# A change to a kernel

A Trainium2 kernel in raw Bass. Each change is traced through the code before it is run; then its result is given, and at the end why.

## The inputs

From the reference program:

~~~python
kernel_name = 'mk_cond_seq_d2_seqx_r8_a44a9b'
~~~

The reference program's inputs, by name, type and shape:

~~~text
x: float32 [16, 128, 128]
cond_1024: float32 [16, 128]
mask_BxS_bk1: bool [16, 128]
L0_cond_norm1_w: float32 [128]
L0_cond_film1_w: float32 [128, 256]
L0_cond_film1_b: float32 [256]
L0_cond_q_w: float32 [128, 128]
L0_cond_q_b: float32 [128]
L0_cond_k_w: float32 [128, 128]
L0_cond_k_b: float32 [128]
L0_cond_v_w: float32 [128, 128]
L0_cond_v_b: float32 [128]
L0_cond_proj_w: float32 [128, 128]
L0_cond_proj_b: float32 [128]
L0_cond_norm2_w: float32 [128]
L0_cond_film2_w: float32 [128, 256]
L0_cond_film2_b: float32 [256]
L0_cond_mlp_w1: float32 [128, 512]
L0_cond_mlp_b1: float32 [512]
L0_cond_mlp_w2: float32 [512, 128]
L0_cond_mlp_b2: float32 [128]
L1_cond_qkv_w: float32 [384, 128]
L1_cond_qkv_b: float32 [384]
L1_cond_proj_w: float32 [128, 128]
L1_cond_proj_b: float32 [128]
L1_cond_fc1_w: float32 [512, 128]
L1_cond_fc1_b: float32 [512]
L1_cond_fc2_w: float32 [128, 512]
L1_cond_fc2_b: float32 [128]
L1_cond_ada_w: float32 [768, 128]
L1_cond_ada_b: float32 [768]
~~~

## The kernel

This version passes the check below. Parts that the changes do not touch are left out, as marked.

~~~python
from contextlib import ExitStack
import concourse.bass as bass
from concourse import mybir
F32 = mybir.dt.float32
F32R = mybir.dt.float32r
BF16 = mybir.dt.bfloat16
I32 = mybir.dt.int32
ALU = mybir.AluOpType
ACT = mybir.ActivationFunctionType
AX = mybir.AxisListType
B, N, C = 16, 128, 128
H, HD = 16, 8
F = 4 * C
FC = F // C
G = 4
EPS = 1e-6
MASKED = -1e9
MASK_ROW, MAX_ROW = 1, 2
TILE = 32
LEAD = 7
_W = [("cond", B), ("film1", 2 * C), ("film2", 2 * C), ("cols0", 16), ("q", C), ("k", C), ("vt", C),
      ("proj", C), ("x_end", 0), ("mlp1", F), ("mlp2", F), ("m_end", 0), ("ada", 6 * C),
      ("cols1", 16), ("q1", C), ("k1", C), ("v1", C), ("proj1", C), ("fc1", F), ("fc2", F)]
W_AT, _n = {}, 0
for _name, _size in _W:
    W_AT[_name] = _n
    _n += _size
W_ALL = _n
_R = [("proj_b", C), ("mlp_b2", C), ("proj1_b", C), ("fc2_b", C), ("gate_b", 2 * C)]
# ... lines 30 to 33 left out
R_ALL = _n
def build(nc, x, weights, rows, mask, gates, out):
    with ExitStack() as ctx:
        def sb(name, shape, dt=F32):
            return ctx.enter_context(nc.sbuf_tensor(name, shape, dt))
        def sem(name):
            return ctx.enter_context(nc.semaphore(name))
        W = sb("W", [128, W_ALL])
        R = sb("R", [128, R_ALL])
        xs = sb("xs", [N, B, C])
        xb = sb("xb", [N, B, C])
        agg = sb("agg", [N, G, 2])
        mean = sb("mean", [N, 2, B])
# ... lines 47 to 60 left out
        pT0 = [sb(f"apT{u}", [N, G, N]) for u in range(2)]
        amax = sb("amax", [N, 2, G])
        aden = sb("aden", [N, 2, G])
        arden = sb("arden", [N, 2, G])
        wvp = sb("wvp", [C, C])
        bias_a = sb("bias_a", [N, C])
        bcol = sb("bcol", [C, N])
        hid = [sb(f"hid{u}", [128, FC, G, N]) for u in range(2)]
        gmul = [sb(f"gmul{u}", [N, G, C]) for u in range(2)]
        cond_e = sb("cond_e", [C, B])
        cond_s = sb("cond_s", [C, B])
        cond_r = sb("cond_r", [C, B])
        silu = sb("silu", [C, B])
        gate_rows = sb("gate_rows", [B, 2, C])
        gate = sb("gate", [N, B, 2, C])
        pbias1 = sb("pbias1", [N, C])
        bcol1 = sb("bcol1", [C, N])
        gtmp = sb("gtmp", [N, G, C])
        dtmp = gtmp[:, 2:4]
        mask_i = gate[:, 0:B // 2].rearrange("n b g c -> n (b g c)").bitcast(I32)
        mask_b = sb("mask_b", [128, B, N], BF16)
        mask_ri = sb("mask_ri", [B, N], I32)
        aug = sb("aug", [B, 3, N])
        aug_rows = nc.dram_tensor("aug_rows", (3, B, N), F32, kind="Internal").ap()
        spare = sb("spare", [N, 1])
        xc = [sb(f"xc{u}", [N, C]) for u in range(4)]
        hc = [sb(f"hc{u}", [C, G, N]) for u in range(2)]
        q_sb, k_sb = pT0
        q_pad = sb("q_pad", [128, 4, B, N])
        k_pad = sb("k_pad", [128, 4, B, N])
        vx = [sb(f"vx{u}", [N, G, 8 * 64]) for u in range(2)]
        nm = [sb(f"nm{u}", [N, 16]) for u in range(2)]
        nmT = [sb(f"nmT{u}", [16, N]) for u in range(2)]
        pT = [shared[:, 4 * u:4 * u + 4] for u in range(2)]
        oT = [sb(f"oT{u}", [128, 2, N]) for u in range(2)]
        rden = [sb(f"rden{u}", [N, 16]) for u in range(2)]
        on = [sb(f"on{u}", [N, 16, HD]) for u in range(2)]
        onT = [sb(f"onT{u}", [C, N]) for u in range(2)]
        attn = [sb(f"attn{u}", [N, C]) for u in range(2)]
        gated = [sb(f"gated{u}", [N, C]) for u in range(2)]
        ps = ctx.enter_context(nc.psum_tensor("ps", [128, 8, 512], F32))
        def bank(i):
            return ps[:, i, :].rearrange("p (g n) -> p g n", g=G)
        def w(name, size=C, at=0):
            a = W_AT[name] + at
            return W[:, a:a + size]
        def row(name, size=C, at=0):
            a = R_AT[name] + at
            return R[:, a:a + size]
        def col(name, j):
            return w(name, 1, j)
        COL = {"q_b": 0, "k_b": 1, "v_b": 2, "n1": 3, "n2": 4, "film1": 5, "film2": 7, "mlp_b1": 9}
        COL1 = {"ada": 0, "v_b": 6, "fc1": 7, "q_b": 11, "k_b": 12}
        names = """x_in0 x_in1 x_in2 x_in3 w_film w_attn0 w_ada w_mlp0 w_block1 rows_in mask_in mask_rin gate_out gate_in y_out
            ident_ok half_ok spare_ok stats_ok film_mm a_hd pb_mm gate_mm film_one film_ok silu_e silu_one silu_ok
            ada_mm ada_ok gate_ok  wvp_mm wvp_ok bias_ok bcol_ok pbias_ok pad_zero aug_ok aug_out aug_in maskb_ok c_vinit
            a_pow a_xn a_xn0 a_xb a_T a_h a_Q a_K a_V a_qT a_kT a_v a_S a_max a_exp a_PT a_pT a_PV a_rden a_res
            b_pow b_xn b_xb b_T b_h b_M1 b_gelu b_M2 b_res
            c_pow c_xb c_gp c_xc c_Tx c_h c_Q c_K c_V c_q c_k c_v c_qs c_ks
            c_S c_max c_NT c_nm c_nms0 c_nms1 c_T c_exp c_PV c_oT c_T2 c_rden c_on c_T3 c_onT c_pr c_at c_ga c_res c_st
            d_pow d_xn d_xb d_T d_h d_M1 d_gelu d_raw d_g0 d_M2 d_gm d_gp d_res""".split()
        s = {n: sem(n) for n in names}
        PER_GROUP = 2 * G + 2
        def stats_end(k, g):
            return PER_GROUP * (G * k + g + 1)
        UP = (2, 0, 1, 3)
        RAW = 3
        K_BANK = (7, 6, 6, 6)
        V_BANK = (4, 6, 6, 6)
        NT_BANK = {1: 6}
        block = ctx.enter_context(nc.Block())
        @block.sync
        def _(sp):
            sp.dma_start(xs[:, 0:G], x[:, 0:G]).then_inc(s["x_in0"], 16)
            for n, (a, b) in enumerate((("q", "x_end"), ("ada", "q1"), ("mlp1", "m_end"), ("q1", None))):
                a, b = W_AT[a], W_AT[b] if b else W_ALL
                sp.dma_start(W[:, a:b], weights[:, a:b]).then_inc(s[("w_attn0", "w_ada", "w_mlp0", "w_block1")[n]], 16)
                if n == 0:
                    for g in range(1, 4):
                        sp.dma_start(xs[:, G * g:G * g + G], x[:, G * g:G * g + G]).then_inc(s[f"x_in{g}"], 16)
            sp.wait_ge(s["pad_zero"], 4)
            sp.wait_ge(s["aug_ok"], 3)
            sp.dma_start(aug_rows.rearrange("k b n -> b k n"), aug[:]).then_inc(s["aug_out"], 16)
            sp.wait_ge(s["aug_out"], 16)
            for k, (to, at) in enumerate(((q_pad, MASK_ROW), (k_pad, MASK_ROW), (k_pad, MAX_ROW))):
                sp.dma_start(to[at:128:TILE].rearrange("r t b n -> r t (b n)"),
                             aug_rows[k].rearrange("b n -> (b n)").partition_broadcast(4).unsqueeze(1)
                             .broadcast_to((4, 4, B * N))).then_inc(s["aug_in"], 16)
            sp.wait_ge(s["gate_ok"], 1)
            sp.dma_start(gates, gate_rows[:].rearrange("b g c -> b (g c)")).then_inc(s["gate_out"], 16)
            sp.wait_ge(s["gate_out"], 16)
            sp.wait_ge(s["maskb_ok"], 1)
            sp.dma_start(gate[:], gates.rearrange("b f -> (b f)").partition_broadcast(128)).then_inc(s["gate_in"], 16)
            def spread(to, of, g, signal):
                sp.dma_start(to[0:128:TILE // HD, :, G * g:G * g + G], of[:]).then_inc(s[signal], 16)
            def spread_q(g):
                sp.wait_ge(s["c_q"], g + 1)
                spread(q_pad, q_sb, g, "c_qs")
            def spread_k(g):
                sp.wait_ge(s["c_k"], g + 1)
                spread(k_pad, k_sb, g, "c_ks")
            def shift(b):
                sp.wait_ge(s["c_nm"], b + 1)
                sp.dma_start(q_pad[MAX_ROW:128:TILE, :, b], nmT[b % 2][:]).then_inc(s["c_nms" + "01"[b % 2]], 16)
            spread_q(0)
            spread_k(0)
            for b in range(B):
                shift(b)
                if b + G < B and b % G == 0:
                    spread_q(b // G + 1)
                if b == 2 or G < b < B - G and b % G == 1:
                    spread_k(b // G + 1)
            for n, (b, size) in enumerate(((0, G), (G, G), (2 * G, G), (3 * G, 2), (3 * G + 2, 1), (3 * G + 3, 1))):
                sp.wait_ge(s["d_res"], n + 1)
                sp.dma_start(out[:, b:b + size], xs[:, b:b + size]).then_inc(s["y_out"], 16)
            sp.wait_ge(s["y_out"], 6 * 16)
        @block.tensor
        def _(pe):
            mm = nc.tensor.matmul
            def transposes(dst, src, signal, far=None):
                for j in range(G):
                    if far is not None and j == G // 2:
                        dst = far
                    ins = nc.tensor.transpose(dst[:, j], src[:, j], ident[:])
                ins.then_inc(signal, 1)
            def a_norm(g):
                pe.wait_ge(s["a_xn"], g + 1)
                if g == 0:
                    pe.wait_ge(s["a_xn0"], 1)
                transposes(bank(0), xn[g % 2], s["a_T"], bank(4 + 3 * g) if g < 2 else None)
            def a_qk(g, n):
                if n == 0:
                    pe.wait_ge(s["a_h"], g + 1)
                    if g < 2:
                        pe.wait_ge(s["a_hd"], g + 1)
                mm(ps[:, 1 + n, :], w("qk"[n]), hT[g % 2][:], start=True, stop=True).then_inc(s[("a_Q", "a_K")[n]], 1)
            def a_value(g):
                pe.wait_ge(s["wvp_ok"], 1)
                for j in range(G):
                    ins = mm(bank(3)[:, j], hT[g % 2][:, j], wvp[:], start=True, stop=True, skip_group_check=True)
                ins.then_inc(s["a_V"], 1)
            def a_scores(g):
                u = g % 2
                pe.wait_ge(s["a_qT"], g + 1)
                pe.wait_ge(s["a_kT"], g + 1)
                for j in range(G):
                    ins = mm(bank(4 + 3 * u)[:, j], qT[u][:, j], kT[u][:, j], start=True, stop=True, skip_group_check=True)
                ins.then_inc(s["a_S"], 1)
                pe.wait_ge(s["a_v"], g + 1)
            def a_turn(g):
                pe.wait_ge(s["a_exp"], G * (g + 1))
                transposes(bank(5), p0[g % 2], s["a_PT"])
            def a_weighted(g):
                pe.wait_ge(s["a_pT"], g + 1)
                if g:
                    pe.wait_ge(s["a_res"], G * g)
                for j in range(G):
                    ins = mm(bank(6)[:, j], pT0[g % 2][:, j], v0[g % 2][:, j], start=True, stop=True, skip_group_check=True)
                ins.then_inc(s["a_PV"], 1)
            def m_norm(p, g, t_bank):
                pe.wait_ge(s[p + "xn"], g + 1)
                if g:
                    pe.wait_ge(s[p + "h"], g)
                transposes(bank(t_bank), xn[g % 2], s[p + "T"])
            def m_up(p, g, w1, h_bank, chunks=range(FC), some=slice(None)):
                for f in chunks[some]:
                    if f == chunks[0]:
                        pe.wait_ge(s[p + "h"], g + 1)
                    if p == "b_" and g:
                        pe.wait_ge(s["b_gelu"], FC * (g - 1) + chunks.index(f) + 1)
                    if p == "d_" and g == 1 and f == RAW:
                        pe.wait_ge(s["d_g0"], 1)
                    if p == "d_" and g > 1:
                        pe.wait_ge(s["d_gelu"], FC * (g - 2) + chunks.index(f) + 1)
                    mm(ps[:, h_bank + f, :], w(w1, C, C * f), hT[g % 2][:], start=True, stop=True).then_inc(s[p + "M1"], 1)
            def m_down(p, g, w2, o_bank, js=range(G)):
                if p == "d_":
                    pe.wait_ge(s["d_gelu"], FC * g) if g else pe.wait_ge(s["d_g0"], 2)
                else:
                    pe.wait_ge(s["b_gelu"], FC * (g + 1))
                if p == "b_" and 0 < g < 3:
                    pe.wait_ge(s["b_res"], g)
                if p == "d_" and g > 1:
                    pe.wait_ge(s["d_gm"], g - 1)
                for j in js:
                    for f in range(FC):
                        ins = mm(bank(o_bank)[:, j], hid[g % 2][:, f, j], w(w2, C, C * f),
                                 start=(f == 0), stop=(f == FC - 1), skip_group_check=True)
                    if j == G - 1 or (p == "d_" and (j == G // 2 - 1 or g == 3 and j == 2)):
                        ins.then_inc(s[p + "M2"], 1)
            def turn_x(b):
                pe.wait_ge(s["c_xc"], b + 1)
                nc.tensor.transpose(ps[:, 6, N * (b % G):N * (b % G) + N], xc[b % 4][:], ident[:]).then_inc(s["c_Tx"], 1)
            def project_q(g):
                pe.wait_ge(s["c_h"], G * (g + 1))
                mm(ps[:, 6, :], w("q1"), hc[g % 2][:], start=True, stop=True).then_inc(s["c_Q"], 1)
            def project_k(g):
                mm(ps[:, K_BANK[g], :], w("k1"), hc[g % 2][:], start=True, stop=True).then_inc(s["c_K"], 1)
            def project_v(g):
                for j in range(G):
                    ins = mm(bank(V_BANK[g])[:, j], hc[g % 2][:, j], w("v1"), start=True, stop=True,
                             skip_group_check=True)
                ins.then_inc(s["c_V"], 1)
            def scores(b):
                if b % G == 0:
                    pe.wait_ge(s["c_qs"], 16 * (b // G + 1))
                    pe.wait_ge(s["c_ks"], 16 * (b // G + 1))
                if b:
                    pe.wait_ge(s["c_max"], 2 * b)
                if b > 1:
                    pe.wait_ge(s["c_exp"], 2 * (b - 2) + 1)
                for t in range(4):
                    for r in range(4):
                        some = slice(TILE * r, TILE * r + TILE)
                        ins = mm(bank(r)[:, t], q_pad[some, t, b], k_pad[some, t, b], start=True, stop=True,
                                 skip_group_check=True)
                ins.then_inc(s["c_S"], 1)
            def scores_t(b):
# ... lines 279 to 288 left out
                for t in range(4):
                    for r in range(4):
                        some = slice(TILE * r, TILE * r + TILE)
                        ins = mm(bank((0, 1, 4, 5)[r])[:, t], k_pad[some, t, b], q_pad[some, t, b], start=True, stop=True,
                                 skip_group_check=True)
                ins.then_inc(s["c_T"], 1)
            def turn_maxima(b):
                pe.wait_ge(s["c_max"], 2 * b + 2)
                nc.tensor.transpose(ps[0:16, NT_BANK.get(b, 7), 3 * N:4 * N], nm[b % 2][:], ident[:]).then_inc(s["c_NT"], 1)
            def weighted(b):
                pe.wait_ge(s["c_exp"], 2 * b + 2)
                pe.wait_ge(s["c_v"], b // G + 1)
                v = vx[b // G % 2][:, b % G].rearrange("n (e j s c) -> n e j s c", e=2, j=4, s=2)
                p = pT[b % 2].rearrange("n (e s) j q -> n e j s q", e=2)
                for e in range(2):
                    for s2 in range(2):
                        for j in range(4):
                            ins = mm(ps[32 * j:32 * j + 32, 4 + e, 0:N], v[:, e, j, s2], p[:, e, j, s2],
                                     start=(s2 == 0), stop=(s2 == 1), skip_group_check=True)
                    ins.then_inc(s["c_PV"], 1)
            def back_a(b):
                pe.wait_ge(s["c_oT"], b + 1)
                if b:
                    pe.wait_ge(s["c_at"], b - 1 if b < B - 2 else b)
                    pe.wait_ge(s["c_onT"], b)
                for e in range(2):
                    ins = nc.tensor.transpose(ps[:, 7, 128 * e:128 * e + 128], oT[b % 2][:, e], ident[:])
                ins.then_inc(s["c_T2"], 1)
            def back_b(b):
                pe.wait_ge(s["c_on"], b + 1)
                nc.tensor.transpose(ps[:, 7, 2 * N:3 * N], on[b % 2][:].rearrange("n h d -> n (h d)"), ident[:]).then_inc(s["c_T3"], 1)
            def back_c(b):
                pe.wait_ge(s["c_onT"], b + 1)
                pe.wait_ge(s["c_nm"], min(b + 4, B))
                mm(ps[:, 7, 3 * N:3 * N + C], onT[b % 2][:], w("proj1"), start=True, stop=True).then_inc(s["c_pr"], 1)
            def step(b):
                scores(b)
# ... lines 326 to 352 left out
            def spin(n):
                for _ in range(n):
                    mm(ps[:, 3, 0:C], ident[:], ident[:], start=True, stop=True)
# ... lines 356 to 364 left out
            pe.wait_ge(s["w_attn0"], 16)
            mm(ps[:, 6, 0:C], w("vt"), w("proj"), start=True, stop=True).then_inc(s["wvp_mm"], 1)
            pe.wait_ge(s["bcol_ok"], 1)
            mm(ps[:, 5, 0:C], bcol[:], w("proj"), start=True, stop=True).then_inc(s["wvp_mm"], 1)
            pe.wait_ge(s["w_ada"], 16)
            pe.wait_ge(s["silu_ok"], 1)
# ... lines 371 to 406 left out
            pe.wait_ge(s["bcol_ok"], 2)
            mm(ps[:, 7, 3 * C:4 * C], bcol1[:], w("proj1"), start=True, stop=True, skip_group_check=True)\
                .then_inc(s["pb_mm"], 1)
            m_down("b_", 0, "mlp2", 5)
            m_norm("b_", 2, 4)
            m_up("b_", 1, "mlp1", 0)
# ... lines 413 to 417 left out
            m_up("b_", 2, "mlp1", 0, some=slice(2, 4))
            m_down("b_", 1, "mlp2", 5)
            project_q(0)
            pe.wait_ge(s["pbias_ok"], 1)
# ... lines 422 to 428 left out
            pe.wait_ge(s["aug_in"], 3 * 16)
            pe.wait_ge(s["b_gelu"], FC * 4)
            scores(0)
            m_down("b_", 2, "mlp2", 5)
            pe.wait_ge(s["c_k"], 1)
            turn_maxima(0)
# ... lines 435 to 437 left out
            pe.wait_ge(s["c_nm"], 1)
            m_down("b_", 3, "mlp2", 7, (0, 1))
            scores_t(0)
            m_down("b_", 3, "mlp2", 7, (2, 3))
            pe.wait_ge(s["c_q"], 2)
            turn_maxima(1)
# ... lines 444 to 464 left out
            def raw_up(f):
                mm(ps[:, 6, :], w("fc1", C, C * f), hT[0][:], start=True, stop=True).then_inc(s["d_M1"], 1)
            for b in range(G, B):
                step(b)
                if b == B - 5:
                    pe.wait_ge(s["c_v"], B // G)
                    m_norm("d_", 0, 6)
                if b == B - 4:
                    pe.wait_ge(s["d_h"], 1)
                    raw_up(0)
                if b == B - 3:
                    pe.wait_ge(s["d_raw"], 1)
                    raw_up(1)
                if b == B - 2:
                    pe.wait_ge(s["d_raw"], 2)
                    m_norm("d_", 1, 6)
                if b == B - 1:
                    pe.wait_ge(s["d_h"], 2)
                    raw_up(2)
            pe.wait_ge(s["c_max"], 2 * B)
            mm(ps[:, RAW, :], w("fc1", C, C * RAW), hT[0][:], start=True, stop=True).then_inc(s["d_M1"], 1)
            back_b(B - 3)
            back_c(B - 4)
            weighted(B - 2)
            back_c(B - 3)
            scores_t(B - 1)
            back_a(B - 2)
            m_up("d_", 1, "fc1", 0, UP, slice(0, 1))
            pe.wait_ge(s["c_exp"], 2 * B - 1)
            m_up("d_", 1, "fc1", 0, UP, slice(1, 3))
            back_b(B - 2)
            weighted(B - 1)
            back_c(B - 2)
            pe.wait_ge(s["d_raw"], 3)
            m_norm("d_", 2, 6)
            back_a(B - 1)
            m_up("d_", 1, "fc1", 0, UP, slice(3, 4))
            back_b(B - 1)
            m_down("d_", 0, "fc2", 5, (0,))
            back_c(B - 1)
            m_down("d_", 0, "fc2", 5, (1, 2, 3))
            m_up("d_", 2, "fc1", 0, UP)
            m_norm("d_", 3, 6)
            pe.wait_ge(s["c_at"], B)
            m_down("d_", 1, "fc2", 7)
            m_up("d_", 3, "fc1", 0, UP)
            m_down("d_", 2, "fc2", 5)
            m_down("d_", 3, "fc2", 7, range(2))
            m_down("d_", 3, "fc2", 6, (2,))
            pe.wait_ge(s["d_gm"], 3)
            m_down("d_", 3, "fc2", 5, (3,))
        @block.scalar
        def _(act):
            a = nc.scalar.activation
            act.dma_start(W[:, 0:W_AT["q"]], weights[:, 0:W_AT["q"]]).then_inc(s["w_film"], 16)
            act.wait_ge(s["spare_ok"], 1)
            a(q_pad[:, 2].rearrange("p b n -> p (b n)"), spare[:].broadcast_to((N, B * N)), ACT.Copy)
            act.wait_ge(s["w_film"], 16)
            act.dma_start(R[:, :], rows.partition_broadcast(128)).then_inc(s["rows_in"], 16)
            a(cond_e[:], w("cond", B), ACT.Exp, scale=-1.0).then_inc(s["silu_e"], 1)
            a(q_pad[:, 3].rearrange("p b n -> p (b n)"), spare[:].broadcast_to((N, B * N)), ACT.Copy)\
                .then_inc(s["pad_zero"], 1)
            act.dma_start(mask_i, mask.rearrange("b n -> (b n)").partition_broadcast(128)).then_inc(s["mask_in"], 16)
            act.dma_start(mask_ri[:], mask).then_inc(s["mask_rin"], 16)
            def affine(p, g, k, src, js=range(G)):
                act.wait_ge(s[p + "T"], g + 1)
                for j in js:
                    b = G * g + j
                    ins = a(hT[g % 2][:, j], src[:, j], ACT.Identity, bias=shift[:, k, b:b + 1],
                            scale=scale[:, k, b:b + 1])
                if G - 1 in js or p == "a_":
                    ins.then_inc(s[p + "h"], 1)
            def a_kv(g):
                act.wait_ge(s["a_K"], g + 1)
                a(kT[g % 2][:], bank(2), ACT.Identity, bias=col("cols0", COL["k_b"])).then_inc(s["a_kT"], 1)
                act.wait_ge(s["a_V"], g + 1)
                a(v0[g % 2][:], bank(3), ACT.Copy).then_inc(s["a_v"], 1)
            def a_exp(g):
                u = g % 2
                act.wait_ge(s["a_max"], g + 1)
                for j in range(G):
                    a(p0[u][:, j], bank(4 + 3 * u)[:, j], ACT.Exp, bias=amax[:, u, j:j + 1],
                      accum_out=aden[:, u, j:j + 1]).then_inc(s["a_exp"], 1)
            act.wait_ge(s["film_ok"], 2)
# ... lines 549 to 554 left out
            for g in range(1, 4):
# ... lines 556 to 560 left out
                a_exp(g)
            def gelus(p, g, func, bcols, bat, h_bank, chunks=range(FC), some=slice(None)):
                for f in chunks[some]:
                    act.wait_ge(s[p + "M1"], FC * g + chunks.index(f) + 1)
                    if g > 1:
                        act.wait_ge(s[p + "M2"], (g - 1) * (2 if p == "d_" else 1))
                    a(hid[g % 2][:, f], bank(h_bank + f), func, bias=col(bcols, bat + f)).then_inc(s[p + "gelu"], 1)
            gelus("b_", 0, ACT.Gelu, "cols0", COL["mlp_b1"], 0)
            affine("b_", 1, 1, bank(4))
# ... lines 570 to 573 left out
            def front_h(b):
                act.wait_ge(s["c_Tx"], {0: G, G: LEAD + 1, LEAD + 1: LEAD + 3}.get(b, b + 1))
                act.wait_ge(s["ada_ok"], 1)
                a(hc[b // G % 2][:, b % G], bank(6)[:, b % G], ACT.Identity, bias=shift[:, 2, b:b + 1],
                  scale=scale[:, 2, b:b + 1]).then_inc(s["c_h"], 1)
            def front_k(g):
                act.wait_ge(s["c_K"], g + 1)
                if g:
                    act.wait_ge(s["c_ks"], 16 * g)
                a(k_sb[:], bank(K_BANK[g]), ACT.Identity, bias=col("cols1", COL1["k_b"])).then_inc(s["c_k"], 1)
            def front_v(g):
                act.wait_ge(s["c_V"], g + 1)
                v = ps[:, V_BANK[g], :].rearrange("n (a k d) -> n a k d", k=2, d=HD)
                slots = vx[g % 2][:].rearrange("n b (a z) -> n (b a) z", z=64)
                for k in range(2):
                    ins = a(slots[:, :, 48 * k:48 * k + HD], v[:, :, k], ACT.Copy)
                ins.then_inc(s["c_v"], 1)
            def weights_of(b, e):
                act.wait_ge(s["c_T"], b + 1)
                a(pT[b % 2][:, 2 * e:2 * e + 2], ps[:, 4 * e:4 * e + 2, :].rearrange("n r (t q) -> n r t q", t=4),
                  ACT.Exp, scale=HD ** -0.5).then_inc(s["c_exp"], 1)
            def turned_o(b):
                act.wait_ge(s["c_T3"], b + 1)
                if b:
                    act.wait_ge(s["c_pr"], b)
                a(onT[b % 2][:], ps[:, 7, 2 * N:3 * N], ACT.Copy).then_inc(s["c_onT"], 1)
            def back_o(b):
                for e in range(2):
                    act.wait_ge(s["c_PV"], 2 * b + e + 1)
                    ins = a(oT[b % 2][:, e], ps[:, 4 + e, 0:N], ACT.Copy)
                ins.then_inc(s["c_oT"], 1)
            def projected(b):
                act.wait_ge(s["c_pr"], b + 1)
                if b > 1:
                    act.wait_ge(s["c_ga"], b - 1)
                a(attn[b % 2][:], ps[:, 7, 3 * N:3 * N + C], ACT.Copy).then_inc(s["c_at"], 1)
            def step(b):
# ... lines 611 to 616 left out
                if b in (B - 4, B - 1):
                    affine("d_", (b - (B - 4)) // 3, 3, bank(6), (0, 1, 2))
                if b in (B - 3, B - 2):
                    raw(b - (B - 3))
# ... lines 621 to 634 left out
            def raw(f):
                act.wait_ge(s["d_M1"], f + 1)
                a(hid[0][:, f], bank(6), ACT.Identity, bias=col("cols1", COL1["fc1"] + f)).then_inc(s["d_raw"], 1)
            gelu = ACT.Gelu_apprx_tanh
            def d_gelus(g, some=slice(None)):
                gelus("d_", g, gelu, "cols1", COL1["fc1"], 0, UP, some)
# ... lines 641 to 660 left out
            a(spare[:], spare[:], gelu)
            act.wait_ge(s["d_M1"], FC)
            a(hid[0][:, RAW], bank(RAW), gelu, bias=col("cols1", COL1["fc1"] + RAW)).then_inc(s["d_g0"], 1)
            act.wait_ge(s["d_raw"], RAW)
            a(hid[0][:, 0:RAW], hid[0][:, 0:RAW], gelu).then_inc(s["d_g0"], 1)
            d_gelus(1)
            affine("d_", 2, 3, bank(6))
# ... lines 668 to 671 left out
        def _(dve):
# ... lines 673 to 677 left out
            def row_sums(k, g):
                base = stats_end(k, g) - PER_GROUP
                if base:
                    dve.wait_ge(s["stats_ok"], base)
                for j in range(G):
                    v.bn_stats(bn[:, j], xs[:, G * g + j]).then_inc(s["stats_ok"], 1)
            def statistics(k, g, rows=True):
                ok = s["stats_ok"]
                base = stats_end(k, g) - PER_GROUP
# ... lines 687 to 693 left out
                if k < 2:
                    v.tensor_tensor(mean_sq[:], agg[:, :, 0], agg[:, :, 0], ALU.mult).then_inc(ok, 1)
                    dve.wait_ge(ok, base + 2 * G + 1)
                    v.scalar_tensor_tensor(out=ve, in0=agg[:, :, 1], scalar=EPS, in1=mean_sq[:], op0=ALU.add, op1=ALU.add)\
                        .then_inc(ok, 1)
                else:
                    v.tensor_copy(mean[:, 0, G * g:G * g + G], agg[:, :, 0]).then_inc(ok, 1)
                    v.tensor_scalar(ve, agg[:, :, 1], EPS, None, ALU.add).then_inc(ok, 1)
            def d_norm(g, js=range(G)):
                dve.wait_ge(s["d_pow"], g + 1)
                if g > 1:
                    dve.wait_ge(s["d_T"], g - 1)
                for j in js:
                    b = G * g + j
                    ins = v.tensor_scalar(xn[g % 2][:, j], xs[:, b], mean[:, 1, b:b + 1], rstd[:, 3, b:b + 1],
                                          ALU.subtract, ALU.mult)
                if G - 1 in js:
                    ins.then_inc(s["d_xn"], 1)
            dve.wait_ge(s["x_in0"], 16)
            statistics(0, 0)
            dve.wait_ge(s["film_mm"], 1)
            for k, c in enumerate(("film1", "film2")):
                v.tensor_scalar(scale[:, k, :], ps[:, 7, 2 * B * k:2 * B * k + B], col("cols0", COL[c]), 1.0,
                                ALU.add, ALU.add).then_inc(s["film_one"], 1)
                v.tensor_scalar(shift[:, k, :], ps[:, 7, 2 * B * k + B:2 * B * k + 2 * B],
                                col("cols0", COL[c] + 1), None, ALU.add).then_inc(s["film_one"], 1)
            dve.wait_ge(s["film_one"], 4)
            for k, n in enumerate(("n1", "n2")):
                v.tensor_scalar(scale[:, k, :], scale[:, k, :], col("cols0", COL[n]), None, ALU.mult)\
                    .then_inc(s["film_ok"], 1)
            dve.wait_ge(s["silu_e"], 1)
            v.tensor_scalar(cond_s[:], cond_e[:], 1.0, None, ALU.add).then_inc(s["silu_one"], 1)
            dve.wait_ge(s["silu_one"], 1)
            v.reciprocal(cond_r[:], cond_s[:]).then_inc(s["silu_one"], 1)
            dve.wait_ge(s["silu_one"], 2)
            v.tensor_tensor(silu[:], w("cond", B), cond_r[:], ALU.mult).then_inc(s["silu_ok"], 1)
            dve.wait_ge(s["a_pow"], 1)
            for b in (2, 3):
                ins = v.tensor_scalar(xn[0][:, b], xs[:, b], rstd[:, 0, b:b + 1], None, ALU.mult)
            ins.then_inc(s["a_xn0"], 1)
            def a_q(g):
                dve.wait_ge(s["a_Q"], g + 1)
                v.tensor_scalar(qT[g % 2][:], bank(1), col("cols0", COL["q_b"]), C ** -0.5, ALU.add, ALU.mult)\
                    .then_inc(s["a_qT"], 1)
            def a_max(g):
                u = g % 2
                dve.wait_ge(s["a_S"], g + 1)
                v.tensor_reduce(amax[:, u, :], bank(4 + 3 * u), AX.X, ALU.max, negate=True).then_inc(s["a_max"], 1)
            def a_turn(g):
                dve.wait_ge(s["a_PT"], g + 1)
                v.tensor_copy(pT0[g % 2][:], bank(5)).then_inc(s["a_pT"], 1)
            def a_residual(g):
                u = g % 2
                dve.wait_ge(s["a_exp"], G * (g + 1))
                v.reciprocal(arden[:, u, :], aden[:, u, :]).then_inc(s["a_rden"], 1)
                dve.wait_ge(s["a_rden"], g + 1)
                dve.wait_ge(s["a_xb"], g + 1)
                dve.wait_ge(s["a_PV"], g + 1)
                for j in range(G):
                    b = G * g + j
                    v.scalar_tensor_tensor(out=xs[:, b], in0=bank(6)[:, j], scalar=arden[:, u, j:j + 1], in1=xb[:, b],
                                           op0=ALU.mult, op1=ALU.add).then_inc(s["a_res"], 1)
            def a_affine(g):
                dve.wait_ge(s["film_ok"], 2)
                dve.wait_ge(s["a_T"], g + 1)
                for j in (2, 3):
                    b = G * g + j
                    ins = v.tensor_scalar(hT[g][:, j], bank(4 + 3 * g)[:, j], scale[:, 0, b:b + 1], shift[:, 0, b:b + 1],
                                          ALU.mult, ALU.add)
                ins.then_inc(s["a_hd"], 1)
# ... lines 764 to 775 left out
            dve.wait_ge(s["rows_in"], 16)
            v.tensor_tensor(bias_a[:], ps[:, 5, 0:C], row("proj_b"), ALU.add).then_inc(s["bias_ok"], 1)
            dve.wait_ge(s["x_in2"], 16)
            statistics(0, 2)
# ... lines 780 to 784 left out
            v.tensor_tensor(gate_rows[:].rearrange("b g c -> b (g c)"), ps[0:B, 6, 2 * C:4 * C], row("gate_b", 2 * C)[0:B, :],
                            ALU.add).then_inc(s["gate_ok"], 1)
            for g in range(4):
                if g < 3:
# ... lines 789 to 799 left out
            def b_residual(g):
                b = G * g
                dve.wait_ge(s["b_M2"], g + 1)
                dve.wait_ge(s["b_xb"], g + 1)
                v.tensor_tensor(xs[:, b:b + G], bank(5 if g < 3 else 7), xb[:, b:b + G], ALU.add).then_inc(s["b_res"], 1)
                dve.wait_ge(s["b_res"], g + 1)
            def d_residual(g, j, n):
                b = G * g + j
                piece = max(j - 1, 0)
                dve.wait_ge(s["d_M2"], 2 * g + (2 if n == G else 1 + piece))
                rows = slice(j, j + n)
                o = bank({2: 6, 3: 5}.get(j, (5, 7)[g % 2]))[:, rows]
                v.tensor_tensor(gmul[g % 2][:, rows], o, gate[:, b:b + n, 1, :], ALU.mult).then_inc(s["d_gm"], 1)
                dve.wait_ge(s["d_gm"], g + 1 + piece)
                dve.wait_ge(s["d_xb"], b + n)
                v.tensor_tensor(xs[:, b:b + n], gmul[g % 2][:, rows], xb[:, b:b + n], ALU.add).then_inc(s["d_res"], 1)
            dve.wait_ge(s["pb_mm"], 1)
            v.tensor_tensor(pbias1[:], ps[:, 7, 3 * C:4 * C], row("proj1_b"), ALU.add).then_inc(s["pbias_ok"], 1)
            def front_x(b):
                dve.wait_ge(s["c_pow"], b // G + 1)
                if b > 3:
                    dve.wait_ge(s["c_Tx"], b - 3)
                v.tensor_scalar(xc[b % 4][:], xs[:, b], mean[:, 0, b:b + 1], rstd[:, 2, b:b + 1], ALU.subtract, ALU.mult)\
                    .then_inc(s["c_xc"], 1)
            def front_q(g):
                dve.wait_ge(s["c_Q"], g + 1)
                dve.wait_ge(s["maskb_ok"], 1)
                if g:
                    dve.wait_ge(s["c_qs"], 16 * g)
                v.scalar_tensor_tensor(out=q_sb[:], in0=bank(6), scalar=col("cols1", COL1["q_b"]),
                                       in1=mask_b[:, G * g:G * g + G], op0=ALU.add, op1=ALU.mult).then_inc(s["c_q"], 1)
            def maxima(b):
                dve.wait_ge(s["c_S"], b + 1)
                for e in range(2):
                    v.tensor_reduce(nm[b % 2][:, 8 * e:8 * e + 8],
                                    ps[:, 2 * e:2 * e + 2, :].rearrange("n r (t k) -> n (r t) k", t=4), AX.X, ALU.max,
                                    negate=True).then_inc(s["c_max"], 1)
            def turned_max(b):
                dve.wait_ge(s["c_NT"], b + 1)
                v.tensor_copy(nmT[b % 2][:], ps[0:16, NT_BANK.get(b, 7), 3 * N:4 * N]).then_inc(s["c_nm"], 1)
            def normalise(b):
                o = ps[:, 7, 0:256].rearrange("n (h z) -> n h z", z=16)
                dve.wait_ge(s["c_T2"], b + 1)
                v.reciprocal(rden[b % 2][:], o[:, :, HD]).then_inc(s["c_rden"], 1)
                dve.wait_ge(s["c_rden"], b + 1)
                v.tensor_tensor(on[b % 2][:], o[:, :, 0:HD], rden[b % 2][:].unsqueeze(2).broadcast_to((N, 16, HD)), ALU.mult)\
                    .then_inc(s["c_on"], 1)
            def next_statistics(b):
                dve.wait_ge(s["c_res"], b + 1)
                v.bn_stats(bn_c[:], xs[:, b]).then_inc(s["c_st"], 1)
                dve.wait_ge(s["c_st"], 4 * b + 1)
                v.bn_aggr(agg_c[:], bn_c[:]).then_inc(s["c_st"], 1)
                dve.wait_ge(s["c_st"], 4 * b + 2)
                v.tensor_scalar(var_eps[:, 3, b:b + 1], agg_c[:, 1:2], EPS, None, ALU.add).then_inc(s["c_st"], 1)
                v.tensor_copy(mean[:, 1, b:b + 1], agg_c[:, 0:1]).then_inc(s["c_st"], 1)
            def step(b):
                maxima(b)
                if b in (9, 10):
                    d_norm(0, (0, 1) if b == 9 else (2, 3))
                if b == B - 3:
                    d_norm(1)
                turned_max(b)
                normalise(b - 2)
                if b % G == 0 and b // G + 1 < B // G:
                    front_q(b // G + 1)
                if 0 <= b - 5:
                    next_statistics(b - 5)
            def turned_o(b):
                dve.wait_ge(s["c_T3"], b + 1)
                v.tensor_copy(onT[b % 2][:], ps[:, 7, 2 * N:3 * N]).then_inc(s["c_onT"], 1)
            def back_o(b):
                for e in range(2):
                    dve.wait_ge(s["c_PV"], 2 * b + e + 1)
                    ins = v.tensor_copy(oT[b % 2][:, e], ps[:, 4 + e, 0:N])
                ins.then_inc(s["c_oT"], 1)
            def projected(b):
                dve.wait_ge(s["c_pr"], b + 1)
                dve.wait_ge(s["c_ga"], b - 1)
                v.tensor_copy(attn[b % 2][:], ps[:, 7, 3 * N:3 * N + C]).then_inc(s["c_at"], 1)
# ... lines 879 to 885 left out
            for b in range(G, 2 * G):
                front_x(b)
            maxima(0)
            turned_max(0)
            b_residual(2)
            statistics(2, 2)
            maxima(1)
            front_q(1)
            turned_max(1)
            b_residual(3)
            for b in range(2, B):
                step(b)
                if b == 2:
                    statistics(2, 3)
            next_statistics(B - 5)
            back_o(B - 2)
            normalise(B - 2)
            next_statistics(B - 4)
            d_norm(2)
            turned_o(B - 2)
            back_o(B - 1)
            projected(B - 2)
            normalise(B - 1)
            next_statistics(B - 3)
            turned_o(B - 1)
            projected(B - 1)
            next_statistics(B - 2)
            next_statistics(B - 1)
            d_norm(3)
            for g in range(3):
                d_residual(g, 0, G)
            d_residual(3, 0, 2)
            d_residual(3, 2, 1)
            d_residual(3, 3, 1)
        @block.gpsimd
        def _(pool):
            p = nc.gpsimd
            p.memset(ident[:], 0.0).then_inc(s["ident_ok"], 1)
            pool.wait_ge(s["ident_ok"], 1)
            p.affine_select(out=ident[:], in_=ident[:], compare_op=ALU.not_equal, fill=1.0, base=0,
                            pattern=[[-1, 128]], channel_multiplier=1).then_inc(s["ident_ok"], 1)
            p.memset(aug[:, 2, :], 1.0).then_inc(s["aug_ok"], 1)
            p.memset(k_pad[:, 0:3].rearrange("p t b n -> p (t b n)"), 0.0).then_inc(s["pad_zero"], 1)
            def root(k, g, signal):
                if k < 3:
                    pool.wait_ge(s["stats_ok"], stats_end(k, g))
                else:
                    pool.wait_ge(s["c_st"], 4 * G * (g + 1))
                pool.wait_ge(s["half_ok"], 1)
                p.tensor_tensor(rstd[:, k, G * g:G * g + G], var_eps[:, k, G * g:G * g + G], half[:, 0:G], ALU.pow)\
                    .then_inc(signal, 1)
            def bias_add(g, bias, signal):
                b = G * g
                p.tensor_tensor(xb[:, b:b + G], xs[:, b:b + G], bias.unsqueeze(1).broadcast_to((N, G, C)), ALU.add)\
                    .then_inc(signal, 1)
            def norm(k, g, p_):
                root(k, g, s[p_ + "pow"])
                pool.wait_ge(s[p_ + "pow"], g + 1)
                if g > 1:
                    pool.wait_ge(s[p_ + "T"], g - 1)
                elif k == 1:
                    pool.wait_ge(s["a_T"], g + 3)
                for j in range(2 if k == 0 and g == 0 else G):
                    b = G * g + j
                    ins = p.tensor_scalar(xn[g % 2][:, j], xs[:, b], rstd[:, k, b:b + 1], 0.0, ALU.mult, ALU.add)
                ins.then_inc(s[p_ + "xn"], 1)
            norm(0, 0, "a_")
            pool.wait_ge(s["ident_ok"], 2)
            pool.wait_ge(s["w_film"], 16)
            p.tensor_scalar(bcol[:], ident[:], 0.0, col("cols0", COL["v_b"]), ALU.mult, ALU.add).then_inc(s["bcol_ok"], 1)
            norm(0, 1, "a_")
            pool.wait_ge(s["bias_ok"], 1)
            bias_add(0, bias_a[:], s["a_xb"])
            norm(0, 2, "a_")
# ... lines 960 to 962 left out
            bias_add(3, bias_a[:], s["a_xb"])
            pool.wait_ge(s["w_ada"], 16)
            p.tensor_scalar(bcol1[:], ident[:], 0.0, col("cols1", COL1["v_b"]), ALU.mult, ALU.add).then_inc(s["bcol_ok"], 1)
            pool.wait_ge(s["mask_rin"], 16)
            p.tensor_scalar(aug[:, 0, :], mask_ri[:], 1.0, 0.0, ALU.mult, ALU.add).then_inc(s["aug_ok"], 1)
            p.tensor_scalar(aug[:, 1, :], mask_ri[:], -MASKED, MASKED, ALU.mult, ALU.add).then_inc(s["aug_ok"], 1)
            for q in range(0, B, 4):
                ins = p.memset(k_pad[:, 3, q:q + 4].rearrange("p b n -> p (b n)"), 0.0)
            ins.then_inc(s["pad_zero"], 1)
            def clear_v(u):
                for b in range(G):
                    ins = p.memset(vx[u][:, b], 0.0)
                ins.then_inc(s["c_vinit"], 1)
            def next_bias(g):
                pool.wait_ge(s["a_res"], G * (g + 1))
                bias_add(g, row("mlp_b2"), s["b_xb"])
            pool.wait_ge(s["rows_in"], 16)
            clear_v(0)
            norm(1, 0, "b_")
# ... lines 982 to 984 left out
            clear_v(1)
            pool.wait_ge(s["mask_in"], 16)
            p.tensor_scalar(mask_b[:].rearrange("p b n -> p (b n)"), mask_i, 1.0, 0.0,
                            ALU.mult, ALU.add).then_inc(s["maskb_ok"], 1)
            norm(1, 3, "b_")
            next_bias(1)
            pool.wait_ge(s["c_vinit"], 2)
            for t in vx:
                for k in range(2):
# ... lines 994 to 996 left out
            def front_x(b):
                pool.wait_ge(s["c_pow"], b // G + 1)
                if b > 3:
                    pool.wait_ge(s["c_Tx"], b - 3)
                p.tensor_scalar(xc[b % 4][:], xs[:, b], mean[:, 0, b:b + 1], rstd[:, 2, b:b + 1], ALU.subtract, ALU.mult)\
                    .then_inc(s["c_xc"], 1)
            def prepare(b):
                p.tensor_tensor(gtmp[:, b % 2], gate[:, b, 0, :], pbias1[:], ALU.mult).then_inc(s["c_gp"], 1)
                pool.wait_ge(s["c_gp"], b + 1)
                p.tensor_tensor(xb[:, b], xs[:, b], gtmp[:, b % 2], ALU.add).then_inc(s["c_xb"], 1)
            def residual(b):
                pool.wait_ge(s["c_at"], b + 1)
                p.tensor_tensor(gated[b % 2][:], attn[b % 2][:], gate[:, b, 0, :], ALU.mult).then_inc(s["c_ga"], 1)
                pool.wait_ge(s["c_ga"], b + 1)
                pool.wait_ge(s["c_xb"], b + 1)
                p.tensor_tensor(xs[:, b], gated[b % 2][:], xb[:, b], ALU.add).then_inc(s["c_res"], 1)
            def d_bias(b):
                pool.wait_ge(s["c_res"], b + 1)
                if b > 1:
                    pool.wait_ge(s["d_xb"], b - 1)
                p.tensor_tensor(dtmp[:, b % 2], gate[:, b, 1, :], row("fc2_b"), ALU.mult).then_inc(s["d_gp"], 1)
                pool.wait_ge(s["d_gp"], b + 1)
                p.tensor_tensor(xb[:, b], xs[:, b], dtmp[:, b % 2], ALU.add).then_inc(s["d_xb"], 1)
            root(2, 0, s["c_pow"])
            pool.wait_ge(s["c_xc"], G)
            next_bias(2)
            next_bias(3)
            root(2, 1, s["c_pow"])
            pool.wait_ge(s["c_xc"], 2 * G)
            pool.wait_ge(s["gate_in"], 16)
            pool.wait_ge(s["pbias_ok"], 1)
            def finish_batch(b):
                if b % G == 0 and b:
                    root(3, b // G - 1, s["d_pow"])
                residual(b)
            for b in range(B):
                if b + LEAD + 1 < B:
                    if (b + LEAD + 1) % G == 0:
                        root(2, (b + LEAD + 1) // G, s["c_pow"])
                    front_x(b + LEAD + 1)
                prepare(b)
                if 0 <= b - 4:
                    finish_batch(b - 4)
                if 0 <= b - 5:
                    d_bias(b - 5)
            for b in range(B - 4, B):
                finish_batch(b)
                d_bias(b - 1)
            root(3, 3, s["d_pow"])
            d_bias(B - 1)
def kernel(**inputs):
    import numpy as np
    import concourse.bacc as bacc
    from concourse.bass_utils import run_bass_kernel_spmd
    a = {k: np.asarray(v) for k, v in inputs.items()}
    l0 = {k[8:]: v for k, v in a.items() if k.startswith("L0_cond_")}
    l1 = {k[8:]: v for k, v in a.items() if k.startswith("L1_cond_")}
    def columns(*vectors):
        cols = np.concatenate([v.reshape(-1, 128) for v in vectors]).T
        return np.concatenate([cols, np.zeros((128, 16 - cols.shape[1]), np.float32)], axis=1)
    r, d, t = np.meshgrid(np.arange(4), np.arange(HD), np.arange(4), indexing="ij")
    order = ((r // 2 * 8 + 2 * t + r % 2) * HD + d).reshape(-1)
    packed = {
        "cond": a["cond_1024"].T, "film1": l0["film1_w"], "film2": l0["film2_w"],
        "cols0": columns(l0["q_b"], l0["k_b"], l0["v_b"], l0["norm1_w"], l0["norm2_w"], l0["film1_b"],
                         l0["film2_b"], l0["mlp_b1"]),
        "q": l0["q_w"], "k": l0["k_w"], "vt": l0["v_w"].T, "proj": l0["proj_w"], "mlp1": l0["mlp_w1"],
        "mlp2": l0["mlp_w2"].reshape(FC, 128, C).transpose(1, 0, 2).reshape(128, F),
        "ada": l1["ada_w"].T,
        "cols1": columns(l1["ada_b"], l1["qkv_b"][2 * C:], l1["fc1_b"], l1["qkv_b"][order], l1["qkv_b"][C + order]),
        "q1": l1["qkv_w"][order].T, "k1": l1["qkv_w"][C + order].T, "v1": l1["qkv_w"][2 * C:].T,
        "proj1": l1["proj_w"].T, "fc1": l1["fc1_w"].T,
        "fc2": l1["fc2_w"].T.reshape(FC, 128, C).transpose(1, 0, 2).reshape(128, F),
    }
    ada_b = l1["ada_b"].reshape(6, C)
    in_map = {
        "x": np.ascontiguousarray(a["x"].transpose(1, 0, 2)),
        "weights": np.ascontiguousarray(np.concatenate([packed[n] for n, size in _W if size], axis=1)),
        "rows": np.concatenate([l0["proj_b"], l0["mlp_b2"], l1["proj_b"], l1["fc2_b"],
                                ada_b[2], ada_b[5]]),
        "mask": a["mask_BxS_bk1"].astype(np.int32),
    }
    nc = bacc.Bacc("TRN2", target_bir_lowering=False, num_devices=1)
    aps = [nc.dram_tensor(n, v.shape, mybir.dt.from_np(v.dtype), kind="ExternalInput").ap() for n, v in in_map.items()]
    gates = nc.dram_tensor("gates", (B, 2 * C), F32, kind="Internal").ap()
    out = nc.dram_tensor("out", (N, B, C), F32, kind="ExternalOutput").ap()
    build(nc, *aps, gates, out)
    result = run_bass_kernel_spmd(nc, [in_map], core_ids=[0])
    return np.ascontiguousarray(result.results[0]["out"].transpose(1, 0, 2))
~~~

## The check

Each version is built for the chip and then run in the instruction-level simulator with its race detector on. The run must end, and the outputs must be finite and agree with the reference within bounds. A version can fail by a data race, a semaphore race, a deadlock, NaN or inf, wrong values, a read of memory that it has not written, or a refusal by the build. The simulator fills memory that was never written with NaN and refuses most reads of bytes that still belong to an earlier tile. The race detector takes semaphore waits and drains, with what follows from them, as order. Queue order serves between TensorE's matmuls and transposes, except in the row-tile case below; on another engine it does not order a compute instruction's write after an earlier compute instruction's read, whatever the distance. It also counts as data races, when nothing orders them, two engines on one PSUM bank and 32-partition quadrant, reads included; two matmuls from different row tiles of one tiling mode into one bank and quadrant; and two Pool instructions in which different Q7 cores both read or both write the same 16 partitions, the cores being counted from each operand's start partition. A wait on an engine's compute instruction covers its earlier compute instructions. Most reads of SBUF or PSUM bytes last written under another tensor's name are refused, padding included.

## Change 1, to the kernel above

~~~diff
--- before.py
+++ after.py
@@ -91,6 +91,7 @@
         vx = [sb(f"vx{u}", [N, G, 8 * 64]) for u in range(2)]
         nm = [sb(f"nm{u}", [N, 16]) for u in range(2)]
         nmT = [sb(f"nmT{u}", [16, N]) for u in range(2)]
+        w2_last = k_pad[:, 0, 0:G].rearrange("p b n -> p (b n)")
         pT = [shared[:, 4 * u:4 * u + 4] for u in range(2)]
         oT = [sb(f"oT{u}", [128, 2, N]) for u in range(2)]
         rden = [sb(f"rden{u}", [N, 16]) for u in range(2)]
@@ -118,7 +119,7 @@
             b_pow b_xn b_xb b_T b_h b_M1 b_gelu b_M2 b_res
             c_pow c_xb c_gp c_xc c_Tx c_h c_Q c_K c_V c_q c_k c_v c_qs c_ks
             c_S c_max c_NT c_nm c_nms0 c_nms1 c_T c_exp c_PV c_oT c_T2 c_rden c_on c_T3 c_onT c_pr c_at c_ga c_res c_st
-            d_pow d_xn d_xb d_T d_h d_M1 d_gelu d_raw d_g0 d_M2 d_gm d_gp d_res""".split()
+            d_pow d_xn d_xb d_T d_h d_M1 d_gelu d_raw d_g0 d_M2 d_gm d_w2 d_gp d_res""".split()
         s = {n: sem(n) for n in names}
         PER_GROUP = 2 * G + 2
         def stats_end(k, g):
@@ -233,6 +234,12 @@
                     if p == "d_" and g > 1:
                         pe.wait_ge(s["d_gelu"], FC * (g - 2) + chunks.index(f) + 1)
                     mm(ps[:, h_bank + f, :], w(w1, C, C * f), hT[g % 2][:], start=True, stop=True).then_inc(s[p + "M1"], 1)
+            def down_last():
+                pe.wait_ge(s["d_w2"], 1)
+                for f in range(FC):
+                    ins = mm(bank(5)[:, 3], hid[1][:, f, 3], w2_last[:, C * f:C * f + C],
+                             start=(f == 0), stop=(f == FC - 1), skip_group_check=True)
+                ins.then_inc(s["d_M2"], 1)
             def m_down(p, g, w2, o_bank, js=range(G)):
                 if p == "d_":
                     pe.wait_ge(s["d_gelu"], FC * g) if g else pe.wait_ge(s["d_g0"], 2)
@@ -512,7 +519,7 @@
             m_down("d_", 3, "fc2", 7, range(2))
             m_down("d_", 3, "fc2", 6, (2,))
             pe.wait_ge(s["d_gm"], 3)
-            m_down("d_", 3, "fc2", 5, (3,))
+            down_last()
         @block.scalar
         def _(act):
             a = nc.scalar.activation
@@ -916,7 +923,9 @@
                 d_residual(g, 0, G)
             d_residual(3, 0, 2)
             d_residual(3, 2, 1)
-            d_residual(3, 3, 1)
+            dve.wait_ge(s["d_M2"], 2 * 3 + 3)
+            dve.wait_ge(s["d_xb"], B)
+            v.tensor_tensor(xs[:, B - 1], bank(5)[:, 3], xb[:, B - 1], ALU.add).then_inc(s["d_res"], 1)
         @block.gpsimd
         def _(pool):
             p = nc.gpsimd
@@ -1044,6 +1053,10 @@
                 d_bias(b - 1)
             root(3, 3, s["d_pow"])
             d_bias(B - 1)
+            pool.wait_ge(s["c_T"], B)
+            for f in range(FC):
+                ins = p.tensor_tensor(w2_last[:, C * f:C * f + C], w("fc2", C, C * f), gate[:, B - 1, 1, :], ALU.mult)
+            ins.then_inc(s["d_w2"], 1)
 def kernel(**inputs):
     import numpy as np
     import concourse.bacc as bacc
~~~

### Trace

1. The diff in order.
 - Hunk 1 adds the view `w2_last = k_pad[:, 0, 0:G]` as [128, 512] F32. It allocates nothing.
 - Hunk 2 adds semaphore `d_w2`.
 - Hunk 3 adds `down_last()` on TensorE: it waits `d_w2` >= 1, then issues four matmuls from `hid[1][:, f, 3]` and `w2_last` into `bank(5)[:, 3]`, with one `d_M2` increment.
 - Hunk 4 replaces `m_down("d_", 3, "fc2", 5, (3,))` by `down_last()`.
 - Hunk 5 replaces `d_residual(3, 3, 1)` on VectorE by waits on `d_M2` >= 9 and `d_xb` >= 16 and a single add into `xs[:, 15]`.
 - Hunk 6 adds to Pool a wait on `c_T` >= 16 and four multiplies `w2_last = fc2 * gate[:, 15, 1, :]`, the last incrementing `d_w2`.

2. Arithmetic. `packed["fc2"]` puts hidden unit 128f + p on partition p and output channel c at column C*f + c. `gate` is filled by `partition_broadcast(128)`, so every partition holds the same row and `gate[:, 15, 1, :]` is indexed by channel. The product scales column c of each chunk by gate[c]. The matmul sum is therefore gate[c] times the unscaled down projection. The old code formed `o * gate[:, b, 1, :]` and then added `xb`. `d_bias(15)` puts `xs + gate * fc2_b` in `xb[:, 15]`, so the bias is gated already. The new add gives the same value up to fp32 rounding. Group 3 uses `hid[3 % 2]` = `hid[1]`, j = 3 is batch 15, and the gate slot is 1 as before.

3. Shapes and operands. `k_pad[:, 0, 0:G]` is 4 x 128 contiguous elements, so `(b n)` gives 512 = FC*C, and slices C*f end at 512. Each Pool multiply has three SBUF operands [128, 128] starting at partition 0. TensorE reads an F32 [128, 128] moving operand from SBUF, the same form as `w(w2, C, C * f)`. The VectorE add has one PSUM input and one SBUF input, which the Trainium skill's PSUM page allows (at most one tensor input from PSUM). The semaphore names add up to 119 with the new one.

4. Can the Pool writes hit `k_pad` bytes that TensorE still reads? Batches 0..3 at t = 0 are read by `scores(b)` and by `scores_t(b)`, which ends in `ins.then_inc(s["c_T"], 1)`. The Pool wait is `pool.wait_ge(s["c_T"], B)`, 16. `weights_of(b, e)` waits `c_T` >= b + 1, so one increment per batch is the count in use, and the final one is the printed `scores_t(B - 1)`. Value 16 means `scores_t(15)` has finished, and earlier TensorE instructions with it. `scores(0..3)` stand before that. The head of `scores_t` is left out, but its matmul loop and increment are printed. No printed line reads `k_pad` on another engine.

5. Can an earlier writer of `k_pad` land late, or race as a second writer?
 - The Pool memset of `k_pad[:, 0:3]` increments `pad_zero`, which sync awaits before the `aug_rows` DMAs.
 - Those DMAs write rows 1 and 2 of each tile; TensorE waits `aug_in` >= 48 before `scores(0)`.
 - `spread_k(0)` writes batches 0..3. `scores(0)` waits `c_ks` >= 16, and the next spread is issued only after `c_k` >= 2, while `front_k(1)` waits `c_ks` >= 16 itself. The DMAs on that semaphore are thus one at a time.
 - Spreads for groups 1..3 touch batches 4..15 only. `shift(b)` writes `q_pad`.
 TensorE passed all of these waits before `scores_t(15)`, so `c_T` = 16 carries them to Pool. The memset against the new Pool write is ordered by the same chain.

6. Are Pool's sources ready? `gate` is loaded under `gate_in`, which Pool awaits before its batch loop; `mask_i` aliases only batches 0..7 of it. The fc2 weights arrive by the DMA for `("q1", None)`, semaphore `w_block1`. Pool has no printed wait on it. The question is whether the order follows through TensorE: `project_q(0)` reads `w("q1")` from that same DMA, and `scores_t(15)` comes much later, so whatever wait TensorE has on `w_block1` reaches Pool by `c_T`. That wait lies in a left-out part; the printed lines require it for the original `q1` read, and its position before `c_T` = 16 is what matters.

7. Pool neighbours. The previous instruction is `d_bias(15)`, which writes `xb[:, 15]`. The four new ones write disjoint columns and read `fc2` and `gate`; none reads another's output. All start at partition 0 with 128 partitions, so each Q7 core keeps its own 16 partitions. The increment on the fourth covers the earlier three for `down_last`, and core-to-core staleness does not arise behind a semaphore wait.

8. `down_last` inputs on TensorE. `hid[1]` for group 3 needs the third round of gelus: `m_down("d_", 3, ...)` just before waits `d_gelu` >= 4*3 = 12, which is the total of groups 1, 2 and 3. The removed call had the same wait, and the two earlier calls of group 3 keep it. Its `d_gm` >= 2 is exceeded by the explicit `pe.wait_ge(s["d_gm"], 3)`.

9. Bank 5 reuse. `m_down("d_", 2, "fc2", 5)` filled it. `d_residual(2, 0, 4)` reads it and makes `d_gm` 3, awaited before `down_last`. While `down_last` writes bank 5, VectorE may run `d_residual(3, 0, 2)` on bank 7 and `d_residual(3, 2, 1)` on bank 6. Earlier ScalarE and VectorE reads of bank 5 (`weights_of`, `back_o`) precede the group 0 down projection through its chain. The start flag at f = 0 clears bits of bank 5 where no other group is open; f = 1..3 add.

10. Counts of `d_M2`. Group 0: call (0,) gives none, call (1, 2, 3) gives two. Groups 1 and 2 give two each, total 6. Group 3: j = 1 gives 7, j = 2 gives 8, `down_last` gives 9. The new wait is 2*3 + 3 = 9. `gelus` needs at most 4. `d_gm` now ends at 5; its highest printed waits are 3 on TensorE and, in `d_residual(3, 2, 1)`, 3 + 1 + 1 = 5. Nothing printed asks for 6.

11. The final add and `xs[:, 15]`. VectorE overwrites bytes it read in `d_norm(3)` and `next_statistics(15)`, and its own queue does not order that. `d_M2` = 9 does: TensorE reached it after `m_norm("d_", 3, 6)`, which waits `d_xn` >= 4, incremented by the last instruction of `d_norm(3)`, and that covers the earlier reads. Pool's read in `d_bias(15)` is closed by `d_xb` >= 16, which also supplies `xb[:, 15]`. The dropped `gmul` write takes its own wait with it, and no reader of that write remains.

12. Does anything wait in a cycle? Pool reaches `c_T` >= 16 after `d_bias(15)`, which already needs `c_at` 16, later than `scores_t(15)`. `d_w2` then rises without help from TensorE's tail, and `down_last` follows. `d_res` counts 3 + 1 + 1 + 1 = 6, so sync's last store, awaiting 6, is released.

13. The riskiest new access is the Pool write over `k_pad` batches 0..3, closed by `pool.wait_ge(s["c_T"], B)`; the read back is closed by `pe.wait_ge(s["d_w2"], 1)`. One point not printed is TensorE's wait on `w_block1`. No fault was found, so the forecast is that the version passes.

Verdict before the run: it passes the check (chance of passing: 93 in 100).

### Result

The version passed the check. It also gave the right result on a Trainium2 chip.

## Why change 1 passed

A near version deadlocked:

~~~text
DeadlockException: Deadlock detected!
simulate(): machine quiescent with 5 timeline(s) still parked — deadlock:
  Core 0: DVE is stuck at I-2879 (EventSemaphore, just before kernel.py:928): d_M2 (Sem214) is 9 and must be >= 10. Everything found on this core that adds to it has run; PE I-1728 (Matmult, kernel.py:240) is the last in program order.
  Core 0: PL is stuck at I-3276 (EventSemaphore, just after kernel.py:1058): barrier_Pool_Activation_PE_DVE_SP_gather (Sem96) is 2 and must be >= 4. DVE I-3271 (Drain, just after kernel.py:928) would add 1, but comes 3 instructions after I-2879, where DVE is stuck; 1 more instruction would add to it.
[cut]
~~~

From that version to this one:

~~~diff
--- before.py
+++ after.py
@@ -924,5 +924,5 @@
             d_residual(3, 0, 2)
             d_residual(3, 2, 1)
-            dve.wait_ge(s["d_M2"], 4 * 2 + 1 + 1)
+            dve.wait_ge(s["d_M2"], 2 * 3 + 3)
             dve.wait_ge(s["d_xb"], B)
             v.tensor_tensor(xs[:, B - 1], bank(5)[:, 3], xb[:, B - 1], ALU.add).then_inc(s["d_res"], 1)
~~~

The decisive rule comes from the code: a wait may ask for no more than the increments its semaphore receives. `d_M2` gets 2 from each of groups 0, 1 and 2 (j = 1 and j = 3), making 6. Group 3 adds one at j = 1, one at j = 2 and one from `down_last()`, making 9. This version waits for `2 * 3 + 3` = 9, which `down_last()` itself supplies.

The near version waited for `4 * 2 + 1 + 1` = 10. Its message says `d_M2` is 9 and must be >= 10, and that everything adding to it has run, the `Matmult` I-1728 being last. VectorE therefore never issues the last add. Pool is then stuck at the closing barrier, 2 of 4, with VectorE's `Drain` I-3271 missing. The other missing addition is likely sync's, since sync needs `d_res` at 6 and that add gives the sixth.

The new memory reuse also holds. `pool.wait_ge(s["c_T"], B)` puts the write over `k_pad[:, 0, 0:G]` after every score matmul, and `pe.wait_ge(s["d_w2"], 1)` puts the read after the write. Scaling column c of `fc2` by gate[c] equals scaling the product, and `xb[:, 15]` already carries the gated bias. A version lacking either of those two waits was not run.

The trace in hindsight. The forecast was right. Step 10 decided it: recounted, `d_M2` reaches 6 after three groups and 7, 8, 9 in group 3, against a wait for 9. Steps 4 and 11 closed the buffer reuse and the overwrite of `xs[:, 15]`. 

Step 6 rested on TensorE's wait for `w_block1` in left-out lines, and step 4 on the unprinted head of `scores_t`. The race detector's pass settles both for the simulator. The chip's right result agrees, without proving the order.

To carry over. When a helper that derives its wait from group and piece is replaced by a handwritten wait, recount every increment of that semaphore through the last group and check that the constant equals the total the new producer reaches.
